# A change to a kernel

A Trainium2 kernel in raw Bass. Each change is traced through the code before it is run; then its result is given, and at the end why.

## The kernel

This version passes the check below. Parts that the changes do not touch are left out, as marked.

~~~python
from contextlib import ExitStack
import numpy as np
import concourse.bass as bass
from concourse import mybir
ALU = mybir.AluOpType
ACT = mybir.ActivationFunctionType
F32 = mybir.dt.float32
BF16 = mybir.dt.bfloat16
F32R = mybir.dt.float32r
AX_X = mybir.AxisListType.X
P = 128
NB, SEQ = 4, 512
TILES = NB * SEQ // P
TPB = SEQ // P
# ... lines 15 to 18 left out
HEADS, DH = 16, 8
PAIRS = HEADS // 2
# ... lines 21 to 28 left out
PARAMS = [
    ("gate", EXPERTS0), ("gf", 1), ("bef", 1), ("ln1_w", 1), ("ln1_b", 1), ("ln2_w", 1), ("ln2_b", 1),
    ("conv_c", 3), ("wqkv", 3 * P), ("proj", P), ("router", EXPERTS1), ("conv_d", 3), ("w_bc", 2 * NSTATE),
    ("b_bc", 1), ("w_dt", DT_RANK), ("b_dt", 1), ("w_dtp", P), ("b_dtp", 1), ("a_log", NSTATE), ("dcoef", 1),
# ... lines 33 to 39 stand in the diff
        out[name] = (at, at + n)
        at += n
    return out, at
def build(nc, x_in, pack_a, pack_b, pack_c, params, consts, out, stages="ABACDC"):
    par_at, par_cols = columns(PARAMS)
    con_at, con_cols = columns(CONSTS)
    with ExitStack() as ctx:
        offset = {}
        def sb(name, shape, dt=F32):
            t = ctx.enter_context(nc.sbuf_tensor(name, shape, dt))
            offset[name] = nc.sbuf_base - int(np.prod(shape[1:])) * (2 if dt == BF16 else 4)
            return t
# ... lines 52 to 57 left out
        mask_qk16 = sb("mask_qk16", [P, P], BF16)
        ident16 = sb("ident16", [P, P], BF16)
        ones16 = sb("ones16", [P, P], BF16)
        x = sb("x", [P, NB, SEQ])
        ha = sb("ha", [P, NB, SEQ])
        hb = sb("hb", [P, NB, SEQ])
        res = sb("res", [P, NB, SEQ])
        xc = sb("xc", [P, NB, SEQ])
# ... lines 66 to 73 stand in the diff
            return par[:, a:b]
        def ccol(name):
            a, b = con_at[name]
            return con[:, a:b]
        def view(at, *shape):
            n = int(np.prod(shape))
            v = arena[:, at:at + n]
            if len(shape) == 1:
                return v
            names = "abcd"[:len(shape)]
            return v.rearrange(f"p ({' '.join(names)}) -> p {' '.join(names)}",
                               **{k: s for k, s in zip(names[1:], shape[1:])})
        def view16(at, *shape):
            n = int(np.prod(shape))
            names = "abcd"[:len(shape)]
            return arena[:, at:at + n // 2].bitcast(BF16).rearrange(
# ... lines 90 to 95 stand in the diff
        hid_hi = [over(f"hid_hi{i}", "arena", 9856 + 2048 * i, [FC, SEQ]) for i in range(2)]
        hid_lo = [over(f"hid_lo{i}", "arena", at, [FC, SEQ]) for i, at in enumerate((2048, 6144))]
# ... lines 98 to 106 left out
        v_aug = view(8192, NB, TPB, P + 1)
        kv_bd, ks_h = view(10368, NB, P), view(10880, NB, 32)
# ... lines 109 to 132 stand in the diff
        soft_a, soft_e, soft_l, soft_r = view(4096, NB, SEQ), view(6144, NB, SEQ), view(8192, NB, SEQ), view(10240, NB, SEQ)
        a_neg = view(16384, NSTATE)
        diag_d = view(16400, P)
        names = """consts_in params_in x_in0 x_in1 x_in2 x_in3 w_in0 w_in1 gates_out gate_in0 gate_in1 x_out bc_out bc_in0 bc_in1 x_tr x_cp
            consts16 ln_mean ln_xc ln_sq ln_var ln_log ln_rs ln_scaled ln_out logits lg_sub lg_exp gate_ok
# ... lines 138 to 146 stand in the diff
        order = []
        count = dict(ln=0, lns=0, x_upd=0, added=0, moe1=0, moe_call=0, w=0, g=0, up=0, attn=0, parts=0)
        for kind in stages:
# ... lines 150 to 177 left out
        def pe_ln(pe, n, src, ready):
            for t in range(NB):
                ready(pe, t)
                pe.matmul(ps[:, t, :], mean_w, src[:, t, :], start=True, stop=True).then_inc(S["ln_mean"], 1)
            for t in range(NB):
                pe.wait_ge(S["ln_sq"], 4 * n + t + 1)
                pe.matmul(ps[:, 4 + t, :], mean_w, sq[:, t, :], start=True, stop=True).then_inc(S["ln_var"], 1)
# ... lines 185 to 196 left out
        def dve_ln(dve, n, src, dst, affine=None):
# ... lines 198 to 203 left out
                dve.tensor_scalar(dst[:, t, :], dst[:, t, :], b, None, ALU.add).then_inc(S["ln_out"], 1)
# ... lines 205 to 207 left out
                    dve.tensor_tensor(dst[:, t, :], xc[:, t, :], rstd[:, t, :], ALU.mult).then_inc(S["ln_out"], 1)
# ... lines 209 to 212 left out
        def pe_router(pe, n, call, w, experts):
            pe.wait_ge(S["ln_out"], 4 * n + 4)
            for i in range(TILES):
                mm = pe.matmul(ps[:, 0, experts * i:experts * (i + 1)],
# ... lines 217 to 549 left out
        def dve_layers(dve, c):
            n0, m0 = c["ln"] + 1, c["lns"]
            with dve.Fori(0, LAYERS // 2) as r:
                l = 2 * r
                for s in range(2):
# ... lines 555 to 562 left out
                    def keys(b):
# ... lines 564 to 566 left out
                    for b in range(NB):
                        bank = 4 + 2 * (b % 2)
# ... lines 569 to 594 left out
                    for b in range(NB):
                        dve.wait_ge(S["ff2_mm"], m + b + 1)
                        dve.scalar_tensor_tensor(out=res[:, b, :], in0=ps[:, 4 + b, :], scalar=w[:, B_C2:B_C2 + 1],
                                                 in1=hb[:, b, :], op0=ALU.add, op1=ALU.add).then_inc(S["res2_ok"], 1)
                    dve_ln(dve, nd + 1, res, ha, (na + 1, w[:, B_G2:B_G2 + 1], w[:, B_BE2:B_BE2 + 1]))
        def sp_layers(sp, c, slot_free):
# ... lines 601 to 605 left out
            with sp.Fori(1, LAYERS // 2) as r:
                l = 2 * r
                for s in range(2):
                    sp.wait_ge(S["ln_out"], 4 * (n0 + 2 * (l + s) - 4) + 8)
                    sp.dma_start(wslot[:, s, 0:B_COLS], pairs[s, r]).then_inc(S[f"w_in{s}"], 16)
# ... lines 611 to 745 stand in the diff
                for lag, tap in ((1, xc), (2, sq)):
# ... lines 747 to 831 stand in the diff
                dve.tensor_scalar(res[:, t, :], ha[:, t, :], w[:, 1:2], None, ALU.mult).then_inc(S["tap_mid"], 1)
            for t in range(NB):
                dve.wait_ge(S["tap_mid"], t + 1)
                dve.scalar_tensor_tensor(out=res[:, t, 1:SEQ], in0=ha[:, t, 0:SEQ - 1], scalar=w[:, 0:1],
                                         in1=res[:, t, 1:SEQ], op0=ALU.mult, op1=ALU.add).then_inc(S["tap_left"], 1)
            for t in range(NB):
                dve.wait_ge(S["tap_left"], t + 1)
                dve.scalar_tensor_tensor(out=res[:, t, 0:SEQ - 1], in0=ha[:, t, 1:SEQ], scalar=w[:, 2:3],
                                         in1=res[:, t, 0:SEQ - 1], op0=ALU.mult, op1=ALU.add).then_inc(S["tap_right"], 1)
        def pe_ssm(pe, c):
            for t in range(NB):
                pe.wait_ge(S["u_ok"], t + 1)
                pe.matmul(ps[0:2 * NSTATE, t, :], pcol("w_bc"), hb[:, t, :], start=True, stop=True).then_inc(S["bc_mm"], 1)
# ... lines 845 to 873 left out
            def sums(j, wait):
                s, t = ITEMS[j % 8]
                wait("ch_ok", j + 1)
                pe.matmul(ps[:, 4 + t, :], ident, ch[:, s, t, :], start=False, stop=False,
                          skip_group_check=True).then_inc(S["sum_mm"], 1)
# ... lines 879 to 934 left out
                dve.tensor_tensor(bc_s[:, t, :], bc_s[:, t, :], bc16[:, 0, t], ALU.subtract).then_inc(S["bc_rest"], 1)
# ... lines 936 to 1001 left out
        def x_ready(c):
            def wait(eng, t):
                if c["prev"] == "":
                    eng.wait_ge(S["x_cp"], t + 1)
                elif c["prev"] == "A":
                    eng.wait_ge(S["added"], c["added"])
                else:
                    eng.wait_ge(S["x_ok"], 4 * c["x_upd"] - 4 + t + 1)
            return wait
# ... lines 1011 to 1042 left out
        def _(pe):
            pe.wait_ge(S["consts_in"], 16)
            for t in range(NB):
                pe.wait_ge(S[f"x_in{t}"], 16)
                for i in range(TPB):
                    mm = pe.transpose(ps[:, t, i * P:(i + 1) * P], x_tok[:, TPB * t + i, :], ident)
# ... lines 1049 to 1051 left out
            for kind, c in order:
# ... lines 1053 to 1058 left out
                elif kind == "B":
                    pe_layers(pe, c)
                    last = n + 2 * LAYERS
# ... lines 1062 to 1070 stand in the diff
                else:
                    pe_ssm(pe, c)
            for t in range(NB):
                x_ready(end)(pe, t)
                for i in range(TPB):
                    mm = pe.transpose(ps[:, t, i * P:(i + 1) * P], x[:, t, i * P:(i + 1) * P], ident)
                mm.then_inc(S["tr_out"], 1)
        @block_.gpsimd
        def _(pool):
# ... lines 1080 to 1086 stand in the diff
            act.wait_ge(S["params_in"], 16)
            exp_call = 0
# ... lines 1089 to 1108 left out
        def _(dve):
# ... lines 1110 to 1112 left out
            dve.tensor_copy(mask_qk16[:, :], ccol("mask_qk")).then_inc(S["consts16"], 1)
# ... lines 1114 to 1118 left out
            for kind, c in order:
# ... lines 1120 to 1130 left out
                elif kind == "B":
# ... lines 1132 to 1136 left out
                    for t in range(NB):
                        dve.wait_ge(S["ln_out"], 4 * last + t + 1)
                        dve.tensor_tensor(x[:, t, :], x[:, t, :], hb[:, t, :], ALU.add).then_inc(S["x_ok"], 1)
                elif kind == "C":
# ... lines 1141 to 1149 stand in the diff
                        dve_weights(dve, c, C_PIECES, 0, 0, piece)
                    dve_split(dve, ha, c["moe_call"])
# ... lines 1152 to 1154 left out
                    for t in range(NB):
                        dve.scalar_tensor_tensor(out=x[:, t, :], in0=hb[:, t, :], scalar=0.5, in1=x[:, t, :],
                                                 op0=ALU.mult, op1=ALU.add).then_inc(S["x_ok"], 1)
                else:
                    dve_ln(dve, n, x, ha)
                    dve.wait_ge(S["ln_out"], 4 * n + 4)
# ... lines 1161 to 1169 left out
def shape_constants():
    at, n = columns(CONSTS)
    c = np.zeros((P, n), np.float32)
    def put(name, v):
        c[:, at[name][0]:at[name][1]] = v
# ... lines 1175 to 1184 left out
    put("cos", np.cos(angle).reshape(TPB, P, DH).transpose(1, 0, 2).reshape(P, -1))
    put("sin", (np.sin(angle) * sign).reshape(TPB, P, DH).transpose(1, 0, 2).reshape(P, -1))
# ... lines 1187 to 1193 stand in the diff
def kernel(**inputs):
    import numpy as _np
# ... lines 1196 to 1210 left out
    at, n = columns(PARAMS)
    params = _np.zeros((P, n), _np.float32)
    def put(name, v):
        v = v.reshape(v.shape[0], -1)
        params[0:v.shape[0], at[name][0]:at[name][1]] = v
# ... lines 1216 to 1242 left out
~~~

## The check

Each version is built for the chip and then run in the instruction-level simulator with its race detector on. The run must end, and the outputs must be finite and agree with the reference within bounds. A version can fail by a data race, a semaphore race, a deadlock, NaN or inf, wrong values, a read of memory that it has not written, or a refusal by the build. The simulator fills memory that was never written with NaN and refuses most reads of bytes that still belong to an earlier tile. The race detector takes semaphore waits and drains, with what follows from them, as order. Queue order serves between TensorE's matmuls and transposes, except in the row-tile case below; on another engine it does not order a compute instruction's write after an earlier compute instruction's read, whatever the distance. It also counts as data races, when nothing orders them, two engines on one PSUM bank and 32-partition quadrant, reads included; two matmuls from different row tiles of one tiling mode into one bank and quadrant; and two Pool instructions in which different Q7 cores both read or both write the same 16 partitions, the cores being counted from each operand's start partition. A wait on an engine's compute instruction covers its earlier compute instructions. Most reads of SBUF or PSUM bytes last written under another tensor's name are refused, padding included.

## Change 1, to the kernel above

~~~diff
--- before.py
+++ after.py
@@ -33,7 +33,7 @@
 ]
 CONSTS = [("ident", P), ("mean", P), ("block", P), ("head_sum", 32), ("head_spread", P),
           ("cos", TPB * DH), ("sin", TPB * DH), ("desc8", 8),
-          ("desc4", 4), ("mask_qk", P), ("tri", P), ("eps", 1), ("tiny", 1)]
+          ("desc4", 4), ("mask_qk", P), ("eps", 1), ("tiny", 1)]
 def columns(table):
     at, out = 0, {}
     for name, n in table:
@@ -66,8 +66,7 @@
         sq = sb("sq", [P, NB, SEQ])
         rstd = sb("rstd", [P, NB, SEQ])
         wslot = sb("wslot", [P, 2, SLOT_COLS])
-        gate_bc = sb("gate_bc", [P, 2, TILES, P])
-        arena = sb("arena", [P, 17 * 1024])
+        arena = sb("arena", [P, 25728])
         ps = ctx.enter_context(nc.psum_tensor("ps", [P, 8, 512], F32))
         def pcol(name):
             a, b = par_at[name]
@@ -90,6 +89,7 @@
                 f"p ({' '.join(names)}) -> p {' '.join(names)}", **{k: s for k, s in zip(names[1:], shape[1:])})
         ident, mean_w, block = ccol("ident"), ccol("mean"), ccol("block")
         eps, tiny = ccol("eps"), ccol("tiny")
+        gate_bc = view(17408, 2, TILES, P)
         gated = view(4096, 2, SEQ)
         silu = view(5120, 2, SEQ)
         hid32 = view(0, FC, SEQ)
@@ -109,24 +109,26 @@
         hid_b = view(11392, 2, FC, SEQ)
         k_exp, k_relu = view(0, NB, TPB, P), view(2048, NB, TPB, P)
         rz, att = view(0, SEQ), view(2048, NB, SEQ)
-        hc, hc_all = view(0, SEQ), res
-        qk16 = view16(512, TPB, 2 * HEADS, 64)
-        vc = view(4608, TPB, HEADS, 32)
-        kt_s, qt_s, q2_s = view16(6656, PAIRS, SEQ), view16(8704, PAIRS, SEQ), view16(10752, PAIRS, SEQ)
-        pv_s = view(6656, TPB, SEQ)
-        y_tok = view(8704, TPB, HEADS, DH)
-        y_t = view(9216, SEQ)
+        hc_all = res
+        qk16 = view16(0, TPB, 2 * HEADS, 64)
+        vc = [view(4096 + 2048 * s, TPB, HEADS, 32) for s in range(2)]
+        kt_s = [view16(8192 + 2048 * s, PAIRS, SEQ) for s in range(2)]
+        qt_s = view16(12288, PAIRS, SEQ)
+        q2_s = [view16(14336 + 2048 * s, PAIRS, SEQ) for s in range(2)]
         NPT = 4
-        pt = view(12800, NPT, 2, SEQ)
-        rope1, rope2 = view(12800, 2, 2 * HEADS, DH), view(13312, 2, 2 * HEADS, DH)
-        rden = view(16896, TPB * HEADS)
-        neg_max = view(16960, TPB, HEADS)
+        pt = view(18432, NPT, 2, SEQ)
+        rope1, rope2 = view(22528, 2, 2 * HEADS, DH), view(23040, 2, 2 * HEADS, DH)
+        pv_s = view(23552, 2, SEQ)
+        y_tok = view(24576, TPB, HEADS, DH)
+        y_t = view(25088, SEQ)
+        rden = view(25600, TPB * HEADS)
+        neg_max = view(25664, TPB, HEADS)
         dt_s, dtx = xc, sq
         da = view(0, 2, NB, SEQ)
         db = view(4096, 2, NB, SEQ)
         hst = view(8192, 2, NB, SEQ)
         ch = view(12288, 2, NB, SEQ)
-        bc_row = sb("bc_row", [3, 2, 2, NB, SEQ], BF16)
+        bc_row = view16(21504, 2, 2, NB, SEQ)[0:3]
         bc_s = view(0, NB, SEQ)[0:2 * NSTATE]
         bc16 = view16(12288, 3, NB, SEQ)[0:2 * NSTATE]
         t1_s = view(2048, NB, SEQ)[0:DT_RANK]
@@ -138,9 +140,9 @@
             gate_tr gate_cp dve_chain x_hi_ok x_parts w_hi_ok w_parts hi_ok val_ok up_mm hid_ok down_mm
             gated_ok added gv_mm silu_ok q_mm q_act qf_ok kv_mm kv_ok k_act kf_ok kvs_mm kvbd_ok den_mm
             den_ok att_mm num_ok rz_ok z_bc att_ok o_mm res1_ok ff1_mm gelu_ok ff2_mm res2_ok x_ok conv_all
-            hc_ok qkv_mm rope_mid rope_ok part1_ok rest_ok part2_ok split_ok k_tr q_tr kt_ok qt_ok m1_ok
-            m_ok sel_ok s1_mm s1_max q2_tr q2_ok s2_mm exp_ok pv_mm pvs_ok pv_tr rden_ok y_ok y_tr yt_ok
-            proj_mm x1_ok pad_ok conv_ok tap_mid tap_left tap_right u_ok bc_mm bc_ok bc_part1 bc_rest
+            rope_ok part1_ok rest_ok part2_ok split_ok side_mm side_free0 side_free1 m1_ok m_ok sel_ok
+            s2_mm exp_ok pv_mm pvs_ok t_mm t_free rden_ok pad_ok conv_ok tap_now tap_mid tap_left tap_right
+            u_ok bc_mm bc_ok bc_part1 bc_rest
             bc_part2 bc_split t1_mm t1_ok z_mm z_act soft_exp soft_u soft_d soft_log soft_s dt_ok dtx_ok
             a_exp a_ok diag_ok bb_mm cb_mm da_ok db_ok scan_ok ch_ok sum_mm tr_out cp_out""".split()
         S = {n: ctx.enter_context(nc.semaphore(n)) for n in names}
@@ -611,135 +613,229 @@
         SCALE = DH ** -0.5
         QROWS = 6 * DH
         MROWS = QROWS + 2
-        UNITS = [(i, hp) for i in range(TPB) for hp in range(PAIRS)]
-        DOWN = list(reversed(range(TPB)))
-        MAX_UNITS = [(i, hp) for i in DOWN for hp in range(PAIRS)]
-        PV_LAG = 3
+        STEPS = 4 * TPB
+        USES = 60
+        TURNS = 6
+        WIDE = {0: 4, 1: 2, 2: 1, 3: 1}
+        def max_heads(i, u):
+            if i == 0:
+                return [8 * (u // 2) + u % 2 + 2 * m for m in range(4)]
+            if i == 1:
+                return [4 * (u // 2) + u % 2, 4 * (u // 2) + u % 2 + 2]
+            return [u]
+        SIDE_USES = ([("qkv", 0, 0), ("qkv", 1, 0), ("key", 0, 0), ("query", 0, 0), ("qkv", 2, 0)]
+                     + [("max", 0, u) for u in range(4)]
+                     + [("key", 1, 0), ("query", 1, 0), ("qkv", 3, 0), ("again", 0, 0)]
+                     + [("max", 1, u) for u in range(8)]
+                     + [("key", 2, 0), ("query", 2, 0), ("again", 1, 0)]
+                     + [("max", 2, u) for u in range(8)]
+                     + [("key", 3, 0), ("query", 3, 0)]
+                     + [("max", 2, u) for u in range(8, 16)]
+                     + [("max", 3, u) for u in range(2)] + [("again", 2, 0)]
+                     + [("max", 3, u) for u in range(2, 16)] + [("again", 3, 0)])
+        USE_AT = {use: n for n, use in enumerate(SIDE_USES)}
+        USES_BY_STEP = [2, 4, 9, 13, 18, 23, 26, 29, 37, 43, 47, 49, 55, 59, 60, 60]
+        def side_bank(n):
+            return 5 + n % 2
+        def side_filled(q, *use):
+            return USES * q + USE_AT[use] + 1
+        def att_x1(c, b):
+            return TURNS * (4 * c["attn"] + b + 1)
         def pe_attention(pe, c):
-            pe.wait_ge(S["pad_ok"], 2 * c["attn"] + 2)
-            with pe.Fori(0, NB) as b:
-                q = 4 * c["attn"] + b
-                pe.wait_ge(S["hc_ok"], q + 1)
-                for i in range(TPB):
-                    pe.matmul(ps[:, i, 0:3 * P], hc[:, i * P:(i + 1) * P], pcol("wqkv"), start=True,
-                              stop=True).then_inc(S["qkv_mm"], 1)
-                def turned(i, kind, bank):
+            q0 = 4 * c["attn"]
+            def side(b, n):
+                q = q0 + b
+                kind, i, u = SIDE_USES[n]
+                bank = side_bank(n)
+                if USES * q // 2 + n // 2:
+                    pe.wait_ge(S[f"side_free{n % 2}"], USES * q // 2 + n // 2)
+                if kind == "qkv":
+                    if i == 0:
+                        pe.wait_ge(S["conv_all"], q + 1)
+                    mm = pe.matmul(ps[:, bank, 0:3 * P], hc_all[:, b, i * P:(i + 1) * P], pcol("wqkv"),
+                                   start=True, stop=True)
+                elif kind in ("key", "query", "again"):
+                    if kind == "again":
+                        pe.wait_ge(S["m_ok"], 4 * q + i + 1)
+                    else:
+                        pe.wait_ge(S["split_ok"], 4 * q + i + 1)
+                    first = HEADS if kind == "key" else 0
                     to = ps[:, bank, :].bitcast(BF16)
                     for hp in range(PAIRS):
-                        at = qk16[:, i, kind * HEADS + 2 * hp:kind * HEADS + 2 * hp + 2, :].rearrange("p h d -> p (h d)")
+                        at = qk16[:, i, first + 2 * hp:first + 2 * hp + 2, :].rearrange("p h d -> p (h d)")
                         mm = pe.transpose(to[:, hp * P:(hp + 1) * P], at, ident16[:, :])
-                    return mm
-                for i in range(TPB):
-                    pe.wait_ge(S["split_ok"], 4 * q + i + 1)
-                    turned(i, 1, 4 + i).then_inc(S["k_tr"], 1)
-                    turned(i, 0, i).then_inc(S["q_tr"], 1)
-                pe.wait_ge(S["kt_ok"], 4 * q + 4)
-                pe.wait_ge(S["qt_ok"], 4 * q + 4)
-                def queries_again(at):
-                    pe.wait_ge(S["m_ok"], 4 * q + at + 1)
-                    if at >= 2:
-                        pe.wait_ge(S["q2_ok"], 4 * q + at - 2 + 1)
-                    turned(DOWN[at], 0, 6 + at % 2).then_inc(S["q2_tr"], 1)
-                for u, (i, hp) in enumerate(MAX_UNITS):
-                    if u >= 3:
-                        pe.wait_ge(S["s1_max"], 32 * q + u - 3 + 1)
+                else:
+                    if u == 0:
+                        done = USE_AT["query", i, 0]
+                        pe.wait_ge(S[f"side_free{done % 2}"], USES * q // 2 + done // 2 + 1)
+                        done = USE_AT["key", i, 0]
+                        pe.wait_ge(S[f"side_free{done % 2}"], USES * q // 2 + done // 2 + 1)
+                    heads = max_heads(i, u)
+                    keys = (i + 1) * P
+                    for m, h in enumerate(heads):
+                        r0 = 64 * (h % 2)
+                        pe.matmul(ps[:, bank, m * keys:(m + 1) * keys], qt_s[r0:r0 + QROWS, h // 2, i * P:(i + 1) * P],
+                                  kt_s[b % 2][r0:r0 + QROWS, h // 2, 0:keys], start=True, stop=False,
+                                  skip_group_check=True)
+                    edge = ps[:, bank, 0:len(heads) * keys].rearrange("p (m k) -> p m k", k=keys)[:, :, i * P:(i + 1) * P]
+                    mm = pe.matmul(edge, ident16[:, :], mask_qk16[:, :].unsqueeze(1).to_broadcast([P, len(heads), P]),
+                                   start=False, stop=True, skip_group_check=True)
+                mm.then_inc(S["side_mm"], 1)
+            def scores(b, j):
+                q, g, k = q0 + b, j // TPB, j % TPB
+                n = SEQ - k * P
+                if j == 0:
+                    for parity in range(2):
+                        pe.wait_ge(S[f"side_free{parity}"], USES * (q + 1) // 2)
+                for r in range(2):
+                    hp = 2 * g + r
+                    if 32 * b + 2 * j + r >= 2:
+                        pe.wait_ge(S["exp_ok"], 32 * q + 2 * (j - 1) + r + 1)
                     for jj in range(2):
                         r0 = 64 * jj
-                        pe.matmul(ps[:, 2 * (u % 3) + jj, 0:(i + 1) * P], qt_s[r0:r0 + QROWS, hp, i * P:(i + 1) * P],
-                                  kt_s[r0:r0 + QROWS, hp, 0:(i + 1) * P], start=True, stop=False)
-                    for jj in range(2):
-                        mm = pe.matmul(ps[:, 2 * (u % 3) + jj, i * P:(i + 1) * P], ident16[:, :], mask_qk16[:, :],
-                                       start=False, stop=True)
-                    mm.then_inc(S["s1_mm"], 1)
-                    if u > PAIRS and hp == PAIRS - 1:
-                        queries_again(u // PAIRS - 1)
-                queries_again(TPB - 1)
-                def scores(u):
-                    k, hp = UNITS[u]
-                    n = SEQ - k * P
-                    if u == 0:
-                        pe.wait_ge(S["q2_ok"], 4 * q + 4)
-                    for jj in range(2):
-                        r0 = 64 * jj
-                        mm = pe.matmul(ps[:, 2 * (u % 2) + jj, 0:n], kt_s[r0:r0 + MROWS, hp, k * P:(k + 1) * P],
-                                       q2_s[r0:r0 + MROWS, hp, k * P:SEQ], start=True, stop=True)
+                        mm = pe.matmul(ps[:, 2 * r + jj, 0:n], kt_s[b % 2][r0:r0 + MROWS, hp, k * P:(k + 1) * P],
+                                       q2_s[b % 2][r0:r0 + MROWS, hp, k * P:SEQ], start=True, stop=True)
                     mm.then_inc(S["s2_mm"], 1)
-                def values(u):
-                    k, hp = UNITS[u]
-                    pe.wait_ge(S["sel_ok"], 32 * q + u + 1)
-                    for jj in range(2):
-                        g, at = (2 * hp + jj) // 4, 32 * ((2 * hp + jj) % 4)
-                        mm = pe.matmul(ps[at:at + 32, 4 + g, k * P:SEQ], vc[:, k, 2 * hp + jj, :],
-                                       pt[:, u % NPT, jj, 0:SEQ - k * P], start=(k == 0), stop=(k == TPB - 1),
-                                       skip_group_check=True)
-                    mm.then_inc(S["pv_mm"], 1)
-                for u in range(32):
-                    if u >= 2:
-                        pe.wait_ge(S["exp_ok"], 32 * q + u - 2 + 1)
-                    scores(u)
-                    if u >= PV_LAG:
-                        values(u - PV_LAG)
-                for u in range(32 - PV_LAG, 32):
-                    values(u)
-                pe.wait_ge(S["exp_ok"], 32 * q + 32)
-                for g in range(4):
-                    pe.wait_ge(S["pvs_ok"], 4 * q + g + 1)
+            def values(b, j):
+                q, g, k = q0 + b, j // TPB, j % TPB
+                if k == 0 and 4 * b + g:
+                    pe.wait_ge(S["pvs_ok"], 4 * q + g)
+                pe.wait_ge(S["sel_ok"], 32 * q + 2 * j + 2)
+                for m in range(4):
+                    mm = pe.matmul(ps[32 * m:32 * m + 32, 4, k * P:SEQ], vc[b % 2][:, k, 4 * g + m, :],
+                                   pt[:, (2 * j + m // 2) % NPT, m % 2, 0:SEQ - k * P], start=(k == 0),
+                                   stop=(k == TPB - 1), skip_group_check=True)
+                mm.then_inc(S["pv_mm"], 1)
+            def turned(b, m):
+                q = q0 + b
+                if TURNS * q + m:
+                    pe.wait_ge(S["t_free"], TURNS * q + m)
+                if m < 4:
+                    pe.wait_ge(S["pvs_ok"], 4 * q + m + 1)
                     for i in range(TPB):
-                        mm = pe.transpose(ps[:, i, g * P:(g + 1) * P], pv_s[:, g, i * P:(i + 1) * P], ident)
-                mm.then_inc(S["pv_tr"], 1)
-                pe.wait_ge(S["y_ok"], q + 1)
-                for i in range(TPB):
-                    mm = pe.transpose(ps[:, 4, i * P:(i + 1) * P], y_tok[:, i].rearrange("p h d -> p (h d)"), ident)
-                mm.then_inc(S["y_tr"], 1)
-                pe.wait_ge(S["yt_ok"], q + 1)
-                pe.matmul(ps[:, 5, :], pcol("proj"), y_t, start=True, stop=True).then_inc(S["proj_mm"], 1)
+                        mm = pe.transpose(ps[:, 7, i * P:(i + 1) * P], pv_s[:, m % 2, i * P:(i + 1) * P], ident)
+                elif m == 4:
+                    for i in range(TPB):
+                        mm = pe.transpose(ps[:, 7, i * P:(i + 1) * P], y_tok[:, i].rearrange("p h d -> p (h d)"), ident)
+                else:
+                    mm = pe.matmul(ps[:, 7, :], pcol("proj"), y_t, start=True, stop=True)
+                mm.then_inc(S["t_mm"], 1)
+            pe.wait_ge(S["pad_ok"], c["attn"] + 1)
+            pe.wait_ge(S["ln_log"], 4 * c["ln"] + 8)
+            for n in range(USES):
+                side(0, n)
+            scores(0, 0)
+            for b in range(NB):
+                for j in range(STEPS):
+                    if j + 1 < STEPS:
+                        scores(b, j + 1)
+                    if b + 1 < NB:
+                        for n in range(USES_BY_STEP[j - 1] if j else 0, USES_BY_STEP[j]):
+                            side(b + 1, n)
+                        if j + 1 == STEPS:
+                            scores(b + 1, 0)
+                    values(b, j)
+                    if j in (5, 9, 13):
+                        turned(b, j // 4 - 1)
+                    if b and j in (1, 3, 4):
+                        turned(b - 1, {1: 3, 3: 4, 4: 5}[j])
+            for m in range(3, TURNS):
+                turned(NB - 1, m)
         def act_attention(act, c):
-            with act.Fori(0, NB) as b:
-                q = 4 * c["attn"] + b
-                def part(i, which, src):
-                    qs, ks = qk16[:, i, 0:HEADS, :], qk16[:, i, HEADS:2 * HEADS, :]
-                    n, first = (3, 0) if which == 1 else (2, 3)
-                    act.activation(qs[:, :, first * DH:(first + n) * DH].rearrange("p h (r d) -> p h r d", d=DH),
-                                   src[:, 0:HEADS, :].unsqueeze(2).to_broadcast([P, HEADS, n, DH]), ACT.Copy)
-                    at = (which - 1) * DH
-                    ins = act.activation(ks[:, :, at:at + 6 * DH].rearrange("p h (r d) -> p h r d", d=3 * DH)[:, :, :, 0:DH],
-                                         src[:, HEADS:2 * HEADS, :].unsqueeze(2).to_broadcast([P, HEADS, 2, DH]), ACT.Copy)
-                    if which == 1:
-                        ins = act.activation(ks[:, :, 5 * DH:6 * DH], src[:, HEADS:2 * HEADS, :], ACT.Copy)
-                    return ins
-                act.wait_ge(S["conv_all"], q + 1)
-                act.activation(hc, hc_all[:, b, :], ACT.Copy).then_inc(S["hc_ok"], 1)
-                for i in range(TPB):
-                    act.wait_ge(S["rope_ok"], 4 * q + i + 1)
-                    part(i, 1, rope1[:, i % 2]).then_inc(S["part1_ok"], 1)
-                    act.wait_ge(S["rest_ok"], 4 * q + i + 1)
-                    part(i, 2, rope2[:, i % 2]).then_inc(S["part2_ok"], 1)
-                for i in range(TPB):
-                    act.wait_ge(S["k_tr"], 4 * q + i + 1)
-                    act.activation(kt_s[:, :, i * P:(i + 1) * P],
-                                   ps[:, 4 + i, :].bitcast(BF16).rearrange("p (a n) -> p a n", n=P),
-                                   ACT.Copy).then_inc(S["kt_ok"], 1)
-                for at, i in enumerate(DOWN):
-                    act.wait_ge(S["q2_tr"], 4 * q + at + 1)
-                    act.activation(q2_s[:, :, i * P:(i + 1) * P],
-                                   ps[:, 6 + at % 2, :].bitcast(BF16).rearrange("p (a n) -> p a n", n=P),
-                                   ACT.Copy).then_inc(S["q2_ok"], 1)
-                for u, (k, hp) in enumerate(UNITS):
-                    n = SEQ - k * P
+            q0 = 4 * c["attn"]
+            def part(b, i, which):
+                q = q0 + b
+                src = (rope1, rope2)[which - 1][:, i % 2]
+                qs, ks = qk16[:, i, 0:HEADS, :], qk16[:, i, HEADS:2 * HEADS, :]
+                n, first = (3, 0) if which == 1 else (2, 3)
+                act.wait_ge(S["rope_ok" if which == 1 else "rest_ok"], 4 * q + i + 1)
+                if which == 1 and i == 0 and q:
+                    act.wait_ge(S["side_mm"], USES * q)
+                act.activation(qs[:, :, first * DH:(first + n) * DH].rearrange("p h (r d) -> p h r d", d=DH),
+                               src[:, 0:HEADS, :].unsqueeze(2).to_broadcast([P, HEADS, n, DH]), ACT.Copy)
+                at = (which - 1) * DH
+                ins = act.activation(ks[:, :, at:at + 6 * DH].rearrange("p h (r d) -> p h r d", d=3 * DH)[:, :, :, 0:DH],
+                                     src[:, HEADS:2 * HEADS, :].unsqueeze(2).to_broadcast([P, HEADS, 2, DH]), ACT.Copy)
+                if which == 1:
+                    ins = act.activation(ks[:, :, 5 * DH:6 * DH], src[:, HEADS:2 * HEADS, :], ACT.Copy)
+                ins.then_inc(S[f"part{which}_ok"], 1)
+            def copied(b, kind, i):
+                q = q0 + b
+                n = USE_AT[kind, i, 0]
+                to = kt_s if kind == "key" else q2_s
+                act.wait_ge(S["side_mm"], USES * q + n + 1)
+                if q >= 2 and i == 0:
+                    act.wait_ge(S["s2_mm"], 32 * (q - 1))
+                act.activation(to[b % 2][:, :, i * P:(i + 1) * P],
+                               ps[:, side_bank(n), :].bitcast(BF16).rearrange("p (a n) -> p a n", n=P),
+                               ACT.Copy).then_inc(S[f"side_free{n % 2}"], 1)
+            def side(b, j):
+                if j == 0:
+                    part(b, 0, 1)
+                    part(b, 1, 1)
+                elif j == 1:
+                    part(b, 0, 2)
+                    part(b, 1, 2)
+                    copied(b, "key", 0)
+                elif j == 2:
+                    part(b, 2, 1)
+                elif j == 3:
+                    part(b, 2, 2)
+                    copied(b, "key", 1)
+                    copied(b, "again", 0)
+                elif j == 4:
+                    part(b, 3, 1)
+                elif j == 5:
+                    part(b, 3, 2)
+                    copied(b, "key", 2)
+                elif j == 6:
+                    copied(b, "again", 1)
+                elif j == 8:
+                    copied(b, "key", 3)
+                elif j == 10:
+                    copied(b, "again", 2)
+                elif j == 14:
+                    copied(b, "again", 3)
+            def exps(b, j):
+                q, n = q0 + b, SEQ - j % TPB * P
+                for r in range(2):
+                    u = 2 * j + r
                     act.wait_ge(S["s2_mm"], 32 * q + u + 1)
-                    if u >= NPT:
-                        act.wait_ge(S["pv_mm"], 32 * q + u - NPT + 1)
-                    act.activation(pt[:, u % NPT, :, 0:n], ps[:, 2 * (u % 2):2 * (u % 2) + 2, 0:n], ACT.Exp,
+                    if 16 * q + j >= 2:
+                        act.wait_ge(S["pv_mm"], 16 * q + j - 1)
+                    act.activation(pt[:, u % NPT, :, 0:n], ps[:, 2 * r:2 * r + 2, 0:n], ACT.Exp,
                                    scale=SCALE).then_inc(S["exp_ok"], 1)
-                for g in range(4):
-                    act.wait_ge(S["pv_mm"], 32 * q + 24 + 2 * g + 2)
-                    act.activation(pv_s[:, g, :], ps[:, 4 + g, :], ACT.Copy).then_inc(S["pvs_ok"], 1)
-                act.wait_ge(S["y_tr"], q + 1)
-                act.activation(y_t, ps[:, 4, :], ACT.Copy).then_inc(S["yt_ok"], 1)
+            def summed(b, g):
+                q = q0 + b
+                act.wait_ge(S["pv_mm"], 16 * q + 4 * g + 4)
+                if 4 * q + g >= 2:
+                    act.wait_ge(S["t_mm"], TURNS * q + g - 1 if g >= 2 else TURNS * (q - 1) + g + 3)
+                act.activation(pv_s[:, g % 2, :], ps[:, 4, :], ACT.Copy).then_inc(S["pvs_ok"], 1)
+            def y_turned(b):
+                q = q0 + b
+                act.wait_ge(S["t_mm"], TURNS * q + 5)
+                act.activation(y_t, ps[:, 7, :], ACT.Copy).then_inc(S["t_free"], 1)
+            for j in range(STEPS):
+                side(0, j)
+            for b in range(NB):
+                for j in range(STEPS):
+                    exps(b, j)
+                    if j % TPB == 0 and 4 * b + j // TPB:
+                        if j:
+                            summed(b, j // TPB - 1)
+                        else:
+                            summed(b - 1, 3)
+                    if b and j == 4:
+                        y_turned(b - 1)
+                    if b + 1 < NB:
+                        side(b + 1, j)
+            summed(NB - 1, 3)
+            y_turned(NB - 1)
         def pool_conv(pool, c):
             w = pcol("conv_c")
-            for b in range(NB):
+            for b in range(1, NB):
                 q = 4 * c["attn"] + b
+                at = 3 * (3 * c["attn"] + b - 1)
                 pool.wait_ge(S["ln_out"], 4 * c["ln"] + 4 + b + 1)
                 h, to = ha[:, b, :], hc_all[:, b, :]
                 pool.tensor_scalar(to, h, w[:, 2:3], None, ALU.mult)
@@ -747,85 +843,173 @@
                     pool.tensor_scalar(tap[:, b, :], h, w[:, 2 - lag:3 - lag], None, ALU.mult)\
                         .then_inc(S["conv_ok"], 1)
                 for lag, tap in ((1, xc), (2, sq)):
-                    pool.wait_ge(S["conv_ok"], 3 * q + 1 + lag)
+                    pool.wait_ge(S["conv_ok"], at + 1 + lag)
+                    if lag == 2:
+                        pool.wait_ge(S["conv_all"], q)
                     pool.tensor_tensor(to[:, lag:SEQ], to[:, lag:SEQ], tap[:, b, 0:SEQ - lag],
                                        ALU.add).then_inc(S["conv_ok" if lag == 1 else "conv_all"], 1)
+        def pool_attention(pool, c):
+            zero = pool.to_reg(0.0)
+            for u in range(NB * 2 * STEPS):
+                edge = pt[:, u % NPT, :, 0:P]
+                pool.wait_ge(S["exp_ok"], 128 * c["attn"] + u + 1)
+                pool.affine_select(edge, edge, [[0, 2], [1, P]], ALU.is_ge, zero, base=0,
+                                   channel_multiplier=-1).then_inc(S["sel_ok"], 1)
+        def pool_pads(pool, c):
+            for v in vc:
+                pool.memset(v[:, :, :, DH:DH + 1], 1.0)
+                pool.memset(v[:, :, :, DH + 1:32], 0.0)
+            pool.memset(qk16[:, :, HEADS:2 * HEADS, QROWS:MROWS], 1.0)
+            pool.memset(qk16[:, :, 0:HEADS, QROWS:64], 0.0)
+            pool.memset(qk16[:, :, HEADS:2 * HEADS, MROWS:64], 0.0).then_inc(S["pad_ok"], 1)
+        def dve_conv(dve, c):
+            w = pcol("conv_c")
+            h, to = ha[:, 0, :], hc_all[:, 0, :]
+            done = 2 * c["attn"]
+            dve.wait_ge(S["ln_out"], 4 * c["ln"] + 5)
+            dve.tensor_scalar(to, h, w[:, 2:3], None, ALU.mult).then_inc(S["tap_now"], 1)
+            dve.wait_ge(S["tap_now"], done + 1)
+            dve.scalar_tensor_tensor(out=to[:, 1:SEQ], in0=h[:, 0:SEQ - 1], scalar=w[:, 1:2], in1=to[:, 1:SEQ],
+                                     op0=ALU.mult, op1=ALU.add).then_inc(S["tap_now"], 1)
+            dve.wait_ge(S["tap_now"], done + 2)
+            dve.scalar_tensor_tensor(out=to[:, 2:SEQ], in0=h[:, 0:SEQ - 2], scalar=w[:, 0:1], in1=to[:, 2:SEQ],
+                                     op0=ALU.mult, op1=ALU.add).then_inc(S["conv_all"], 1)
         def dve_attention(dve, c):
-            dve.memset(qk16, 0.0).then_inc(S["pad_ok"], 1)
-            dve.wait_ge(S["pad_ok"], 2 * c["attn"] + 1)
-            dve.memset(qk16[:, :, HEADS:2 * HEADS, QROWS:MROWS], 1.0)
-            dve.memset(vc[:, :, :, DH:DH + 1], 1.0)
-            dve.memset(vc[:, :, :, DH + 1:32], 0.0).then_inc(S["pad_ok"], 1)
-            dve.wait_ge(S["pad_ok"], 2 * c["attn"] + 2)
-            with dve.Fori(0, NB) as b:
-                q = 4 * c["attn"] + b
-                cos, sin = ccol("cos"), ccol("sin")
-                def rope(i):
-                    dve.wait_ge(S["qkv_mm"], 4 * q + i + 1)
-                    qk = ps[:, i, 0:2 * P].rearrange("p (h d) -> p h d", d=DH)
-                    half = DH // 2
-                    def row(table, a, n):
-                        return table[:, i * DH + a:i * DH + a + n].unsqueeze(1).to_broadcast([P, 2 * HEADS, n])
-                    if i >= 2:
-                        dve.wait_ge(S["split_ok"], 4 * q + i - 2 + 1)
-                    dve.tensor_tensor(rope1[:, i % 2], qk, row(cos, 0, DH), ALU.mult)
-                    dve.tensor_tensor(rope2[:, i % 2, :, 0:half], qk[:, :, half:DH], row(sin, 0, half), ALU.mult)
-                    dve.tensor_tensor(rope2[:, i % 2, :, half:DH], qk[:, :, 0:half], row(sin, half, half), ALU.mult)
-                    dve.tensor_copy(vc[:, i, :, 0:DH], ps[:, i, 2 * P:3 * P].rearrange("p (h d) -> p h d", d=DH))\
-                       .then_inc(S["rope_mid"], 1)
-                    dve.wait_ge(S["rope_mid"], 4 * q + i + 1)
-                    dve.tensor_tensor(rope1[:, i % 2], rope1[:, i % 2], rope2[:, i % 2],
-                                      ALU.add).then_inc(S["rope_ok"], 1)
-                def rest(i):
-                    dve.wait_ge(S["part1_ok"], 4 * q + i + 1)
-                    dve.tensor_tensor(rope2[:, i % 2], rope1[:, i % 2], qk16[:, i, :, 0:DH],
-                                      ALU.subtract).then_inc(S["rest_ok"], 1)
-                def part3(i):
-                    dve.wait_ge(S["part2_ok"], 4 * q + i + 1)
-                    left = rope2[:, i % 2]
-                    dve.tensor_tensor(qk16[:, i, 0:HEADS, 5 * DH:6 * DH], left[:, 0:HEADS, :],
-                                      qk16[:, i, 0:HEADS, 3 * DH:4 * DH], ALU.subtract)
-                    dve.tensor_tensor(qk16[:, i, HEADS:2 * HEADS, 2 * DH:3 * DH], left[:, HEADS:2 * HEADS, :],
-                                      qk16[:, i, HEADS:2 * HEADS, DH:2 * DH], ALU.subtract).then_inc(S["split_ok"], 1)
-                rope(0)
-                rope(1)
-                for i in range(TPB):
-                    rest(i)
-                    if i >= 1:
-                        part3(i - 1)
-                    if 1 <= i < TPB - 1:
-                        rope(i + 1)
-                part3(TPB - 1)
-                for i in range(TPB):
-                    dve.wait_ge(S["q_tr"], 4 * q + i + 1)
-                    dve.tensor_copy(qt_s[:, :, i * P:(i + 1) * P],
-                                    ps[:, i, :].bitcast(BF16).rearrange("p (a n) -> p a n", n=P)).then_inc(S["qt_ok"], 1)
-                for u, (i, hp) in enumerate(MAX_UNITS):
-                    dve.wait_ge(S["s1_mm"], 32 * q + u + 1)
-                    dve.tensor_reduce(neg_max[:, i, 2 * hp:2 * hp + 2],
-                                      ps[:, 2 * (u % 3):2 * (u % 3) + 2, 0:(i + 1) * P], AX_X, ALU.max,
-                                      negate=True).then_inc(S["s1_max"], 1)
-                    if hp == PAIRS - 1:
-                        m1 = qk16[:, i, 0:HEADS, QROWS:QROWS + 1]
-                        m2 = qk16[:, i, 0:HEADS, QROWS + 1:QROWS + 2]
-                        dve.wait_ge(S["s1_max"], 32 * q + u + 1)
-                        dve.tensor_copy(m1, neg_max[:, i, :].unsqueeze(2)).then_inc(S["m1_ok"], 1)
-                        dve.wait_ge(S["m1_ok"], 4 * q + u // PAIRS + 1)
-                        dve.tensor_tensor(m2, neg_max[:, i, :].unsqueeze(2), m1, ALU.subtract).then_inc(S["m_ok"], 1)
-                for u in range(32):
-                    edge = pt[:, u % NPT, :, 0:P]
-                    dve.wait_ge(S["exp_ok"], 32 * q + u + 1)
-                    dve.scalar_tensor_tensor(out=edge, in0=edge, scalar=3e38,
-                                             in1=ccol("tri").unsqueeze(1).to_broadcast([P, 2, P]), op0=ALU.min,
-                                             op1=ALU.mult).then_inc(S["sel_ok"], 1)
-                dve.wait_ge(S["pv_tr"], q + 1)
-                pv = ps[:, 0:4, :].rearrange("p i (h d) -> p (i h) d", d=32)
-                dve.reciprocal(rden.unsqueeze(2), pv[:, :, DH:DH + 1]).then_inc(S["rden_ok"], 1)
-                dve.wait_ge(S["rden_ok"], q + 1)
-                dve.tensor_tensor(y_tok.rearrange("p i h d -> p (i h) d"), pv[:, :, 0:DH],
-                                  rden.unsqueeze(2).to_broadcast([P, TPB * HEADS, DH]), ALU.mult).then_inc(S["y_ok"], 1)
-                dve.wait_ge(S["proj_mm"], q + 1)
-                dve.tensor_tensor(hb[:, b, :], hb[:, b, :], ps[:, 5, :], ALU.add).then_inc(S["x1_ok"], 1)
+            q0 = 4 * c["attn"]
+            cos, sin = ccol("cos"), ccol("sin")
+            def filled(b, *use):
+                dve.wait_ge(S["side_mm"], side_filled(q0 + b, *use))
+                n = USE_AT[use]
+                return side_bank(n), S[f"side_free{n % 2}"]
+            def rope(b, i):
+                q = q0 + b
+                bank, free = filled(b, "qkv", i, 0)
+                qk = ps[:, bank, 0:2 * P].rearrange("p (h d) -> p h d", d=DH)
+                half = DH // 2
+                def row(table, a, n):
+                    return table[:, i * DH + a:i * DH + a + n].unsqueeze(1).to_broadcast([P, 2 * HEADS, n])
+                if i == 0 and q >= 2:
+                    dve.wait_ge(S["pv_mm"], 16 * (q - 1))
+                dve.tensor_tensor(rope1[:, i % 2], qk, row(cos, 0, DH), ALU.mult)
+                dve.tensor_tensor(rope2[:, i % 2, :, 0:half], qk[:, :, half:DH], row(sin, 0, half), ALU.mult)
+                dve.tensor_tensor(rope2[:, i % 2, :, half:DH], qk[:, :, 0:half], row(sin, half, half), ALU.mult)
+                dve.tensor_copy(vc[b % 2][:, i, :, 0:DH], ps[:, bank, 2 * P:3 * P].rearrange("p (h d) -> p h d", d=DH))\
+                   .then_inc(free, 1)
+                n = USE_AT["qkv", i, 0]
+                dve.wait_ge(free, USES * q // 2 + n // 2 + 1)
+                dve.tensor_tensor(rope1[:, i % 2], rope1[:, i % 2], rope2[:, i % 2],
+                                  ALU.add).then_inc(S["rope_ok"], 1)
+            def rest(b, i):
+                dve.wait_ge(S["part1_ok"], 4 * (q0 + b) + i + 1)
+                dve.tensor_tensor(rope2[:, i % 2], rope1[:, i % 2], qk16[:, i, :, 0:DH],
+                                  ALU.subtract).then_inc(S["rest_ok"], 1)
+            def part3(b, i):
+                dve.wait_ge(S["part2_ok"], 4 * (q0 + b) + i + 1)
+                left = rope2[:, i % 2]
+                dve.tensor_tensor(qk16[:, i, 0:HEADS, 5 * DH:6 * DH], left[:, 0:HEADS, :],
+                                  qk16[:, i, 0:HEADS, 3 * DH:4 * DH], ALU.subtract)
+                dve.tensor_tensor(qk16[:, i, HEADS:2 * HEADS, 2 * DH:3 * DH], left[:, HEADS:2 * HEADS, :],
+                                  qk16[:, i, HEADS:2 * HEADS, DH:2 * DH], ALU.subtract).then_inc(S["split_ok"], 1)
+            def queries(b, i):
+                bank, free = filled(b, "query", i, 0)
+                dve.tensor_copy(qt_s[:, :, i * P:(i + 1) * P],
+                                ps[:, bank, :].bitcast(BF16).rearrange("p (a n) -> p a n", n=P)).then_inc(free, 1)
+            def maxima(b, i, units):
+                keys = (i + 1) * P
+                for u in units:
+                    bank, free = filled(b, "max", i, u)
+                    heads = max_heads(i, u)
+                    step = heads[1] - heads[0] if len(heads) > 1 else 1
+                    dve.tensor_reduce(neg_max[:, i, heads[0]:heads[-1] + 1:step],
+                                      ps[:, bank, 0:len(heads) * keys].rearrange("p (m k) -> p m k", k=keys), AX_X, ALU.max,
+                                      negate=True).then_inc(free, 1)
+            def max_rows(b, i):
+                q = q0 + b
+                n = USE_AT["max", i, 16 // WIDE[i] - 1]
+                m1 = qk16[:, i, 0:HEADS, QROWS:QROWS + 1]
+                m2 = qk16[:, i, 0:HEADS, QROWS + 1:QROWS + 2]
+                dve.wait_ge(S[f"side_free{n % 2}"], USES * q // 2 + n // 2 + 1)
+                dve.wait_ge(S[f"side_free{(n - 1) % 2}"], USES * q // 2 + (n - 1) // 2 + 1)
+                dve.tensor_copy(m1, neg_max[:, i, :].unsqueeze(2)).then_inc(S["m1_ok"], 1)
+                dve.wait_ge(S["m1_ok"], 4 * q + i + 1)
+                dve.tensor_tensor(m2, neg_max[:, i, :].unsqueeze(2), m1, ALU.subtract).then_inc(S["m_ok"], 1)
+            def side(b, j):
+                if j == 0:
+                    rope(b, 0)
+                    rope(b, 1)
+                    rest(b, 0)
+                    rest(b, 1)
+                elif j == 1:
+                    part3(b, 0)
+                    part3(b, 1)
+                    queries(b, 0)
+                elif j == 2:
+                    rope(b, 2)
+                    maxima(b, 0, range(4))
+                    rest(b, 2)
+                    max_rows(b, 0)
+                elif j == 3:
+                    part3(b, 2)
+                    queries(b, 1)
+                    rope(b, 3)
+                elif j == 4:
+                    maxima(b, 1, range(5))
+                    rest(b, 3)
+                elif j == 5:
+                    maxima(b, 1, range(5, 8))
+                    max_rows(b, 1)
+                    part3(b, 3)
+                    queries(b, 2)
+                elif j == 6:
+                    maxima(b, 2, range(2))
+                elif j == 7:
+                    maxima(b, 2, range(2, 5))
+                elif j == 8:
+                    maxima(b, 2, range(5, 8))
+                    queries(b, 3)
+                    maxima(b, 2, range(8, 11))
+                elif j == 9:
+                    maxima(b, 2, range(11, 16))
+                    max_rows(b, 2)
+                    maxima(b, 3, range(1))
+                elif j == 10:
+                    maxima(b, 3, range(1, 4))
+                elif j == 11:
+                    maxima(b, 3, range(4, 6))
+                elif j == 12:
+                    maxima(b, 3, range(6, 12))
+                elif j == 13:
+                    maxima(b, 3, range(12, 16))
+                    max_rows(b, 3)
+            def normed(b, g):
+                q = q0 + b
+                dve.wait_ge(S["t_mm"], TURNS * q + g + 1)
+                if g == 0 and q:
+                    dve.wait_ge(S["t_mm"], TURNS * (q - 1) + 5)
+                pv = ps[:, 7, :].rearrange("p (i h d) -> p i h d", i=TPB, d=32)
+                r = rden[:, TPB * 4 * g:TPB * 4 * g + 16].rearrange("p (i h) -> p i h", h=4)
+                dve.reciprocal(r.unsqueeze(3), pv[:, :, :, DH:DH + 1]).then_inc(S["rden_ok"], 1)
+                dve.wait_ge(S["rden_ok"], 4 * q + g + 1)
+                dve.tensor_tensor(y_tok[:, :, 4 * g:4 * g + 4, :], pv[:, :, :, 0:DH],
+                                  r.unsqueeze(3).to_broadcast([P, TPB, 4, DH]), ALU.mult).then_inc(S["t_free"], 1)
+            def added_back(b):
+                q = q0 + b
+                dve.wait_ge(S["t_mm"], TURNS * q + 6)
+                dve.tensor_tensor(hb[:, b, :], hb[:, b, :], ps[:, 7, :], ALU.add).then_inc(S["t_free"], 1)
+            for j in range(STEPS):
+                side(0, j)
+            for b in range(NB):
+                for j in range(STEPS):
+                    if j in (6, 10, 14):
+                        normed(b, j // 4 - 1)
+                    if b and j == 2:
+                        normed(b - 1, 3)
+                    if b and j == 5:
+                        added_back(b - 1)
+                    if b + 1 < NB:
+                        side(b + 1, j)
+            normed(NB - 1, 3)
+            added_back(NB - 1)
         def dve_conv_d(dve, c):
             w = pcol("conv_d")
             for t in range(NB):
@@ -1062,9 +1246,8 @@
                     pe_ln(pe, last + 1, ha, lambda pe, t: pe.wait_ge(S["ln_out"], 4 * last + t + 1))
                 elif kind == "C":
                     pe_ln(pe, n + 1, hb, lambda pe, t: pe.wait_ge(S["ln_out"], 4 * n + t + 1))
-                    pe.wait_ge(S["ln_out"], 4 * n + 8)
                     pe_attention(pe, c)
-                    pe_ln(pe, n + 2, hb, lambda pe, t: pe.wait_ge(S["x1_ok"], 4 * c["attn"] + 4))
+                    pe_ln(pe, n + 2, hb, lambda pe, t: pe.wait_ge(S["t_free"], att_x1(c, NB - 1)))
                     pe_router(pe, n + 2, c["moe_call"], pcol("router"), EXPERTS1)
                     pe.wait_ge(S["gate_cp"], c["moe_call"] + 1)
                     pe_experts1(pe, c)
@@ -1080,7 +1263,10 @@
             pool.wait_ge(S["params_in"], 16)
             for kind, c in order:
                 if kind == "C":
+                    x_ready(c)(pool, NB - 1)
+                    pool_pads(pool, c)
                     pool_conv(pool, c)
+                    pool_attention(pool, c)
         @block_.scalar
         def _(act):
             act.wait_ge(S["consts_in"], 16)
@@ -1141,9 +1327,9 @@
                     dve_ln(dve, n, x, hb)
                     dve.wait_ge(S["ln_out"], 4 * n + 4)
                     dve_ln(dve, n + 1, hb, ha, (c["lns"], pcol("ln1_w"), pcol("ln1_b")))
-                    dve.wait_ge(S["ln_out"], 4 * n + 8)
+                    dve_conv(dve, c)
                     dve_attention(dve, c)
-                    dve.wait_ge(S["x1_ok"], 4 * c["attn"] + 4)
+                    dve.wait_ge(S["t_free"], att_x1(c, NB - 1))
                     dve_ln(dve, n + 2, hb, ha, (c["lns"] + 1, pcol("ln2_w"), pcol("ln2_b")))
                     dve.wait_ge(S["ln_out"], 4 * n + 12)
                     for piece in range(C_PIECES):
@@ -1187,7 +1373,6 @@
     put("desc8", 8.0 - np.arange(8))
     put("desc4", 4.0 - np.arange(4))
     put("mask_qk", np.where(i[None, :] <= i[:, None], 0.0, NEG))
-    put("tri", i[None, :] >= i[:, None])
     put("eps", 1e-5)
     put("tiny", 1e-6)
     return c
~~~

### Trace

1. Hunks in order.
 - CONSTS: `tri` (128 columns) goes.
 - Allocation: `gate_bc` moves into the arena, which grows from 17408 to 25728 words.
 - Views: `vc`, `kt_s`, `q2_s` get two slots. `qk16`, `pt`, `rope1/2`, `pv_s`, `y_tok`, `y_t`, `rden`, `neg_max` move. `bc_row` becomes an arena view.
 - Semaphores: `side_mm`, `side_free0/1`, `t_mm`, `t_free`, `tap_now` replace the old set.
 - Attention on PE, ACT and DVE is unrolled over batches. Banks 0-3 hold scores, 4 values, 5-6 side work, 7 turns.
 - Pool gains pads and the causal select; DVE takes the batch 0 convolution.
 - PE and DVE entry and exit waits change; `put("tri")` goes.

2. Space. `gate_bc` is 2*16*128 = 4096 words, 17408..21504. `bc_row` is 2*2*4*512/2 = 4096 words, 21504..25600. The change is +8320 -4096 -4096 -128 = 0 words. The views run: `qk16` 0..4096, `vc` ..8192, `kt_s` ..12288, `qt_s` ..14336, `q2_s` ..18432, `pt` ..22528, ropes ..23552, `pv_s` ..24576, `y_tok` ..25088, `y_t` ..25600, then 64+64 = 25728. None overlap within attention.

3. Do `gate_bc` and `bc_row` collide with `pt` and the ropes in time? The gates of a C stage follow `pe_ln(n + 2)`, which waits `att_x1`. Stage D follows x updates that depend on that. The DMA lines are left out; nothing printed opposes the order.

4. Use list: 5+4+4+8+3+8+2+8+3+15 = 60, matching `USES`. Can two engines' increments of `side_free` meet one wait? PE issues use n only after `USES*q//2 + n//2`, that is, after the previous use of that parity is freed. One increment per parity is outstanding at a time, so the counts are exact. `t_free` is chained by `TURNS*q + m` likewise. For `conv_all`, Pool waits `q` before its own increment, so at b=1 DVE's increment comes first.

5. Convolution. At b=1, `at`=0: two taps give `conv_ok` 2, the lag 1 add waits 2, and lag 2 waits 3. Three increments per batch and nine per call match `3 * (3*attn + b-1)`. On DVE, `tap_now` 1 and 2 order each read after its write.

6. Rope slots: the old wait on `split_ok` is gone. `rope(b,2)` rewrites slot 0, which `part3(b,0)` read on DVE. It waits `side_mm` for use 4; PE issued use 2 (key 0) before that, after `split_ok` 4q+1. `rope(b,3)` needs use 11, behind key 1 and `split_ok` 4q+2. Both are ordered.

7. `qk16` for the next batch: ACT waits `side_mm` 60q before part 1, so every transpose of the previous batch is done. `m1`/`m2` write columns 48-49 after the maxima, which waited for the query's release. The stale m rows in a query transpose are not read, since the maxima use `QROWS`=48. Pads fill query 48..63, key 48..63 and `vc` 8..31 before `pad_ok`; nothing is unwritten.

8. Two-slot reuse. Copies into slot b%2 wait `s2_mm` 32(q-1), so batches to q-2 are scored. `rope` waits `pv_mm` 16(q-1) for `vc`. `exps` waits `pv_mm` 16q+j-1, so step J-2 has been consumed before its two `pt` slots are refilled. `pv_s` at g=2 waits turn 0; at g=0 it waits 6(q-1)+3, which covers turn 2. `y_tok` at g=0 waits 6(q-1)+5. Each closes.

9. Pool select: `affine_select` keeps n - p >= 0, the same triangle as `tri`. It waits `exp_ok` per unit, 128 per call, all in SBUF. `values` waits `sel_ok` 32q+2j+2, the second unit of the step.

10. Deadlock, middle batch. Step 0: PE issues scores 1 and uses 0-1. ACT does exps 0, `summed(b-1,3)`, then part 1 after DVE's ropes. `values(b,0)` waits `pvs_ok` 4q, which that `summed` gives. Step 1: PE may hold at key 0 for `split_ok`, but ACT can run exps 1, because scores 1 is issued and `pv_mm` 16q is met. Step 3: use 11 needs use 9 copied by ACT after exps 3, with scores 3 issued at step 2. Step 4: turn 5 needs `y_turned`, which needs turn 4 of step 3. Steps 8 to 14: uses 29-36, 37-42, 43-46, 47-48, 49-54, 55-58, 59 match DVE's ranges and ACT's copies. At step 15 `scores(b+1,0)` waits for all 60. No cycle appears.

11. Banks. The entry wait on `ln_log` 4n+8 clears banks 4-7, if `ln_log` counts four per norm (its line is left out). Banks 0-3 were read before `ln_sq`. Different row tiles in one side bank, such as max3 u1 then u2 (uses 43, 45, both bank 6), are separated by the `side_free1` wait. Within one unit all heads share a parity: u=0 gives 0,2,4,6. Scores put the two row tiles in different banks.

12. Accumulation in the max unit. For i=0 four matmuls each use `start=True` in one bank, then one mask matmul uses `start=False` over all four heads. The Trainium skill's page on PSUM says that a first matmul clears the written bits of the whole 2 KiB bank in its quadrants. Heads 0, 2 and 4 therefore have clear bits when the mask arrives, and only head 6 adds. The mask overwrites the others' diagonal block with 0 or NEG. At i=1 the first of two heads loses its diagonal block the same way; i=2,3 have one head and are right.

13. Does that reach the output? `neg_max` becomes 0 for three of four heads at i=0. At i=1 it becomes -max(0, scores of the first 128 keys) for one of two. It is only the softmax shift: `m1`/`m2` are added through the rows of ones for every key of a query, and the sum in column DH divides it out. `scores` recomputes the true products with a single `start=True` matmul per bank. The quotient is unchanged unless exp overflows or every term underflows, which needs a score beyond about 88/0.354 = 249. Score sizes depend on `wqkv` and the inputs, which are not printed. The removed `min 3e38` guarded masked positions against inf, which hints at caution or at large scores; the new select discards such values.

14. `values`: four heads sit in four quadrants of bank 4, `start` at k=0 covers columns 0..511 of its own quadrant, and later k add. The heads' clears do not touch each other.

15. Weighing. Ordering, space and counts close. The one real defect is the cleared bits of step 12, harmless in exact terms and harmful only with very large scores, where inf/inf or 0/0 would give NaN. The riskiest new access is the reuse of `kt_s`/`q2_s` by ACT, closed by `act.wait_ge(S["s2_mm"], 32 * (q - 1))`. The forecast is a pass, with NaN as the main alternative.

Verdict before the run: it passes the check (chance of passing: 68 in 100).

### Result

The version produced NaN or inf.

~~~text
NonfiniteError: dt.float32@ps_set+1024:[[4096, 128], [1, 1024]]_acted has 3 nonfinite elements, 0.002288818359375%
~~~

## Trying a fix

Steps 12 and 13 found it. `ps_set+1024` with 1024 columns is banks 2-3, so `exps` at k=0, r=1, n=512; its 3 nonfinite elements are the overflow step 13 allowed. Only the first head matmul of a unit may carry `start=True`.

~~~diff
--- before.py
+++ after.py
@@ -676,5 +676,5 @@
                         r0 = 64 * (h % 2)
                         pe.matmul(ps[:, bank, m * keys:(m + 1) * keys], qt_s[r0:r0 + QROWS, h // 2, i * P:(i + 1) * P],
-                                  kt_s[b % 2][r0:r0 + QROWS, h // 2, 0:keys], start=True, stop=False,
+                                  kt_s[b % 2][r0:r0 + QROWS, h // 2, 0:keys], start=(m == 0), stop=False,
                                   skip_group_check=True)
                     edge = ps[:, bank, 0:len(heads) * keys].rearrange("p (m k) -> p m k", k=keys)[:, :, i * P:(i + 1) * P]
~~~

Later heads of a unit now find clear bits in their own disjoint columns and overwrite, leaving every bit set, so the mask adds to all heads and `neg_max` is the true masked maximum, as before the change. No wait, count or space moves, and `values` keeps its separate quadrants. The remaining risk is a race or deadlock in the unrolled attention that the early stop hid; the retraced waits close, so a pass is likely. Chance of passing: 85 in 100.

The patched version passed the check.

The run confirms the cure: with correct shifts the outputs are finite and agree with the reference, and no race or deadlock showed; no chip ran it. It adds no order and gives up nothing: several heads still share a bank and one mask matmul. Issuing each head's mask matmul right after its score matmul, before the next `start=True`, would also do, at more instructions (not run).

## Why change 1 failed

A `start=True` matmul clears the written bits of its whole bank in the quadrants it writes, and a later `start=False` matmul adds only where the bit is set. The rule is the Trainium skill's PSUM page, measured on trn2. Before the change each head had its own bank, `2 * (u % 3) + jj`. A chip gets the wrong shift too; whether its output turns NaN depends on the overflow meeting an unmasked key, or on every term of a query underflowing (not run).

The trace in hindsight. Step 12 found the fault, and step 13 named both the overflow and its threshold. Step 15 then weighed them too lightly: "harmless in exact terms and harmful only with very large scores", with NaN kept only as "the main alternative". It assumed, unchecked, that raw scores stay below about 250.

The inputs' sizes are not printed, but the code argues against that bet. It spends a whole pass on `neg_max`, splits the maximum into `m1` and `m2`, and clamped with `scalar=3e38`, a guard against inf from exp. Step 13 saw the clamp, then leaned on the new select to discard such values. The select runs after exp has written its output, and it keeps unmasked positions, so it cannot replace the lost shift. A shift that becomes 0 for 12 of 16 heads in the first query block should have outweighed the clean ordering results.

The patched version passed with every wait and count as it was, which bears out the ordering and space of steps 2 to 11.

To carry over. When several matmul groups share one PSUM bank and quadrant and a later `start=False` matmul must add to an earlier result, check that no other `start=True` matmul comes between the two there. Groups in different quadrants, as in `values`, do not clear each other. Treat a lost softmax maximum as a possible overflow: the shift cancels only while exp stays finite and the sum is not zero.
